# A change to a kernel

A Trainium2 kernel in raw Bass. Each change is traced through the code before it is run; then its result is given, and at the end why.

## The inputs

The reference program's inputs, by name, type and shape:

~~~text
L0_attn_x: float32 [8, 512, 128]
L0_attn_W_in: float32 [4, 128, 776]
L0_attn_conv_w: float32 [4, 512, 4]
L0_attn_conv_b: float32 [4, 512]
L0_attn_dt_bias: float32 [4, 8]
L0_attn_A_log: float32 [4, 8]
L0_attn_D: float32 [4, 8]
L0_attn_gate_norm_w: float32 [4, 256]
L0_attn_W_out: float32 [4, 256, 128]
L0_attn_block_norm_w: float32 [4, 128]
L0_attn_final_norm_w: float32 [128]
L0_ffn_norm_weight: float32 [128]
L0_ffn_router_w: float32 [8, 128]
L0_ffn_sw1: float32 [128, 512]
L0_ffn_sb1: float32 [512]
L0_ffn_sw2: float32 [512, 128]
L0_ffn_sb2: float32 [128]
L0_ffn_ew1: float32 [8, 128, 512]
L0_ffn_eb1: float32 [8, 512]
L0_ffn_ew2: float32 [8, 512, 128]
L0_ffn_eb2: float32 [8, 128]
L0_c: float32 [8, 128]
L0_wmod: float32 [128, 768]
~~~

## The kernel

This version passes the check below. Parts that the changes do not touch are left out, as marked.

~~~python
import concourse.bass as bass
from concourse import mybir
from contextlib import ExitStack
F32 = mybir.dt.float32
BF16 = mybir.dt.bfloat16
F32R = mybir.dt.float32r
ACT = mybir.ActivationFunctionType
ALU = mybir.AluOpType
AX = mybir.AxisListType
P = 128
NB, L, DM = 8, 512, 128
NL, DI, NH, HD, DS = 4, 256, 8, 32, 128
CH = 128
NC = L // CH
# ... lines 15 to 18 left out
NPAR = 60
NX = NE + 1
HT = HE // P
F_B1, F_B2, F_NW, F_FW, F_RW = 0, NX * HT, NX * HT + NX, NX * HT + NX + 1, NX * HT + NX + 2
NPAR2 = F_RW + NE
K_ID, K_MASK, K_SEL, K_SELX = 0, 128, 640, 1664
K_SELD, K_M1, K_M2, K_EPS5, K_EPS8, K_TRI = 1920, 1952, 1953, 1954, 1955, 1956
# ... lines 26 to 32 stand in the diff
TW = 512
NT = 2 * NB * L // TW + NE - 1
ROW = DM + 2
# ... lines 36 to 39 left out
def wait(eng, sem, value):
    if isinstance(value, int) and value <= 0:
        return
    eng.wait_ge(sem, value)
def build(nc, x, w_in, w_out, par, cst, c_t, wmod, par2, w1, w2, out):
    ctx = ExitStack()
    with ctx:
        scope = [ctx]
        def sb(name, cols, dt=F32, parts=P):
            return scope[0].enter_context(nc.sbuf_tensor(name, [parts, cols], dt))
        def sem(name):
            return ctx.enter_context(nc.semaphore(name))
        bank = [ctx.enter_context(nc.psum_tensor(f"bank{i}", [P, 512], F32)) for i in range(8)]
# ... lines 53 to 55 left out
        CST = sb("CST", NCST)
        MOD = sb("MOD", 48)
        ident = CST[:, K_ID:K_ID + P]
# ... lines 59 to 66 stand in the diff
        PAR2 = sb("PAR2", NPAR2)
        RW = sb("RW", HE)
        WS = sb("WS", 2 * HE, F32R)
# ... lines 70 to 89 left out
        nselb = sb("nselb", 1024, BF16)
        WA = [sb(f"WA{t}", P) for t in range(6)]
        WDT = sb("WDT", 32)
        WO_raw = sb("WO_raw", 2 * DM)
# ... lines 94 to 100 stand in the diff
        ecs, wdec, spend = sb("ecs", P), sb("wdec", P), sb("spend", 32, BF16)
        PC, P4 = sb("PC", P, BF16), sb("P4", L, BF16, parts=32)
        DTW, dec = sb("DTW", 2 * P + 32), sb("dec", 32)
        xtok = [sb(f"xtok{c}", 384) for c in range(NC)]
        dtx = [sb(f"dtx{c}", DI) for c in range(NC)]
        xw = [sb(f"xw{c}", DI) for c in range(NC - 1)]
        E = [sb(f"E{g}", 512) for g in range(2)]
        M = [sb(f"M{i}", 512) for i in range(4)]
        S = [None] + [sb(f"S{c}", DI) for c in range(1, NC)]
        E2 = [sb(f"E2_{t}", 384) for t in range(2)]
        zs = sb("zs", 2 * 2 * L)
# ... lines 112 to 134 left out
        TM = sb("TM", 2 * NT, I32)
# ... lines 136 to 150 left out
        s_x = [sem(f"x{q}_in") for q in range(4)]
        s_cst, s_par, s_mod = sem("cst_in"), sem("par_in"), sem("mod_in")
        const_v, const_p = sem("const_v"), sem("const_p")
        bn_v, rstd_a, xn_v, xt_mm, xt_ev = sem("bn_v"), sem("rstd_a"), sem("xn_v"), sem("xt_mm"), sem("xt_ev")
        xr_mm = sem("xr_mm")
        cs_a, mod_mm, mod_v = sem("cs_a"), sem("mod_mm"), sem("mod_v")
        wa = [sem(f"wa{t}") for t in range(6)]
        zc_a, dec_a = sem("zc_a"), sem("dec_a")
        tap_v = [sem(f"tap{t}_v") for t in range(4)]
# ... lines 160 to 166 stand in the diff
        sq_a, ss_mm, ry_a, out_mm, o_v = sem("sq_a"), sem("ss_mm"), sem("ry_a"), sem("out_mm"), sem("o_v")
        s_ffw, s_out = sem("ffw_in"), sem("out_done")
        setup_v = sem("setup_v")
        raw_in, split_p, unit_out, pad_out = [sem(n) for n in ("raw_in", "split_p", "unit_out", "pad_out")]
        padt_p, iota_p = sem("padt_p"), sem("iota_p")
        s1_a, s1_v, fms_mm, mean_mm = sem("s1_a"), sem("s1_v"), sem("fms_mm"), sem("mean_mm")
        s2_a, var_mm, nrm_v, mod2_v, msm_mm = sem("s2_a"), sem("var_mm"), sem("nrm_v"), sem("mod2_v"), sem("msm_mm")
        n_v, nh_a, nl_v, lg_mm, ex_a = [sem(n) for n in ("n_v", "nh_a", "nl_v", "lg_mm", "ex_a")]
        tx_mm, stage_a, dest_p, rt_v, pos_mm = [sem(n) for n in ("tx_mm", "stage_a", "dest_p", "rt_v", "pos_mm")]
        xs_out = [sem(f"xs{c}_out") for c in range(8)]
        u_mm, r_a, hh_v, hl_v, dn_mm, es_a = [sem(n) for n in ("u_mm", "r_a", "hh_v", "hl_v", "dn_mm", "es_a")]
        fo_v, bt_mm, base_a, map_v, dg_v, gb_mm, gb_a = [sem(n) for n in ("fo_v", "bt_mm", "base_a", "map_v", "dg_v", "gb_mm", "gb_a")]
        xr_in = [sem(f"xr{i}_in") for i in range(XD)]
        w1_in, w2_in = [sem(f"w1{i}_in") for i in range(2)], [sem(f"w2{i}_in") for i in range(2)]
        xt2_mm, xh_a, xl_v, yt_mm, y_v = [sem(n) for n in ("xt2_mm", "xh_a", "xl_v", "yt_mm", "y_v")]
        rs_out = [sem(f"rs{c}_out") for c in range(8)]
        ra_in = [sem(f"ra{b}_in") for b in range(NB)]
        fin_sum, fin_gb, fin_o = sem("fin_sum"), sem("fin_gb"), sem("fin_o")
# ... lines 185 to 214 left out
        def _(sp):
# ... lines 216 to 221 left out
            sp.dma_start(CST[:, :], cst).then_inc(s_cst, 16)
# ... lines 223 to 236 left out
            def body(k, A, B, C, N, W=None):
                if W:
# ... lines 239 to 241 left out
                    sp.dma_start(RW[:, :], src[:, bass.ds(col, HE)]).then_inc(raw_in, 16)
# ... lines 243 to 249 left out
                for t in range(6):
                    if N:
                        wait(sp, pj_mm, 6 * k + t + 1)
                        sp.dma_start(WA[t][:, :], rows(w_in, at[t], P)).then_inc(wa[t], 16)
                if A:
                    if B:
                        wait(sp, d_mm, 8 * k)
                    wait(sp, part_p, 4 * k + 4)
                    sp.dma_start(PC[:, :], p2[:, :]).then_inc(p4_in, 16)
                    for c in range(1, NC):
                        sp.dma_start(P4[:, c * CH:(c + 1) * CH], p2[32 * c:32 * c + 32, :]).then_inc(p4_in, 16)
                if W == "up" or W == "down":
                    first = sp.snap((k - 3) * P)
                    wait(sp, split_p, 2 * k)
                    sp.dma_start(WD[bass.ds(first, P), 0:2 * HE], WS[:, :].bitcast(F32)).then_inc(unit_out, 16)
                    sp.wait_ge(padt_p, 2)
                    for half in range(2):
                        slot = sp.snap((k - 3) * 2048 + half * 1024)
                        sp.dma_start(XS[bass.ds(slot, 1024), :].rearrange("(p n) d -> p (n d)", p=P),
                                     PADT[:, :]).then_inc(pad_out, 16)
            steps_with_weights(sp, body)
            def load_slots(i):
                row = sp.value_load(TM[0:1, i:i + 1], min_val=0, max_val=SLOTS - TW)
                if i >= XD:
                    returned(sp, i - XD)
                sp.dma_start(XR[i % XD][:, :], XS[bass.ds(row, TW), :].rearrange("(p n) d -> p (n d)", p=P)).then_inc(xr_in[i % XD], 16)
            def load_up(i):
# ... lines 277 to 279 left out
                sp.dma_start(W1B[i % 2][:, 0:2 * HE + HT].bitcast(F32), WD[bass.ds(unit, P), 0:2 * HE + HT]).then_inc(w1_in[i % 2], 16)
            def load_down(i):
# ... lines 282 to 284 left out
                sp.dma_start(W2B[i % 2][:, 0:2 * HE + 1].bitcast(F32), WD[bass.ds(unit + NE * P, P), 0:2 * HE + 1]).then_inc(w2_in[i % 2], 16)
# ... lines 286 to 313 left out
        def _(pe):
            mm = nc.tensor.matmul
# ... lines 316 to 337 left out
            pe.wait_ge(const_v, 2)
            pe.wait_ge(sqh_a, 1)
            mm(bank[0][:, :], mean128[:, :], sqh[:, :], start=True, stop=True).then_inc(ms_mm, 1)
# ... lines 341 to 343 left out
            def square_mean_of_h(n):
# ... lines 345 to 349 left out
                mm(first_bank(n)[:, :], mean128[:, :], sqf[0][:, :], start=True, stop=True).then_inc(fms_mm, 1)
            def mean(n):
                wait(pe, s1_v, 3 * n + 2)
                wait(pe, s1_a, 3 * n + 2)
                mm(first_bank(n)[:, :], mean128[:, :], xT[:, n * L:(n + 1) * L], start=True, stop=True).then_inc(mean_mm, 1)
            def variance(n):
# ... lines 356 to 359 left out
                mm(second_bank(n)[:, :], mean128[:, :], sqf[own_set(n)][:, :], start=True, stop=True).then_inc(var_mm, 1)
            def square_mean_of_m(n):
                wait(pe, s2_a, 6 * n + 4)
                mm(second_bank(n)[:, :], mean128[:, :], sqf[own_set(n)][:, :], start=True, stop=True).then_inc(msm_mm, 1)
# ... lines 364 to 369 left out
            def body(k, A, B, C, N):
                j, i2 = k - 1, k - 2
                if B and not A:
                    wait(pe, dta_a, 5 * STEPS)
# ... lines 374 to 383 left out
                def project(t):
                    wait(pe, wa[t], 16 * (k + 1))
                    wait(pe, tap_v[t - 2], 4 * (k + 1))
                    mm(bank[t % 2][:, :], WA[t][:, :], hn[:, :], start=True, stop=True).then_inc(pj_mm, 1)
                def square_mean():
# ... lines 389 to 394 left out
                    mm(bank[6][:, :], mean256[:, :], sqy[1][:, :], start=False, stop=True).then_inc(ss_mm, 1)
                def project_out():
# ... lines 397 to 399 left out
                    mm(bank[7][:, :], WO[:, 0:DM], y2[0][:, :], start=True, stop=False)
                    mm(bank[7][:, :], WO[:, DM:2 * DM], y2[1][:, :], start=False, stop=True).then_inc(out_mm, 1)
                def turn(c):
                    if c == 0:
                        if A:
                            wait(pe, up_a, k + 1)
# ... lines 406 to 413 left out
                    for n, t in enumerate((X0, X1, TB)):
                        ins = nc.tensor.transpose(bank[TURN_BANK[c]][:, n * P:(n + 1) * P],
                                                  xbc[t][:, c * CH:(c + 1) * CH], ident)
                    ins.then_inc(t_mm, 1)
                def decays(n):
                    pair, g = 2 * (n // 2), n % 2
                    for b in range(2):
                        if n:
                            wait(pe, e_a, 8 * j + 2 * n + b - 1)
                        else:
# ... lines 424 to 435 stand in the diff
                            q = 32 * (pair + b)
                            ins = mm(bank[2 + b][:, n4 * P:(n4 + 1) * P], selb[q:q + 32, hh * P:(hh + 1) * P],
                                     PC[q:q + 32, :], start=False, stop=(n4 == 3), tile_position=(q, 0))
                            if n4 == 3:
                                ins.then_inc(d_mm, 1)
                def within(c):
                    wait(pe, m_v, 8 * j + 4 * (c // 2) + 3 + c % 2)
# ... lines 443 to 448 left out
                    for hh in range(NH):
                        q = 32 * (hh % 4)
                        ins = mm(bank[6 + hh // 4][q:q + 32, c * CH:(c + 1) * CH], dtx[c][:, hh * HD:(hh + 1) * HD],
                                 M[2 * (hh // 4) + c % 2][:, (hh % 4) * CH:(hh % 4 + 1) * CH], start=True, stop=True,
                                 tile_position=(0, q))
                    ins.then_inc(y_mm, 1)
                if B:
                    decays(0)
                    wait(pe, silu_a, 6 * j + 6)
                    wait(pe, s_v, 5 * j)
                    for c in range(NC):
                        cs = slice(c * CH, (c + 1) * CH)
                        ins = mm(bank[5][:, cs], xbc[TB][:, cs], xbc[TC][:, cs], start=True, stop=True)
                    ins.then_inc(g_mm, 1)
# ... lines 463 to 470 left out
                def rows_of_heads(t):
# ... lines 472 to 475 left out
                    mm(bank[4][:, 128:512], selxb[0:32, t * P:(t + 1) * P], P4[:, 128:512],
# ... lines 477 to 497 left out
                    decays(3)
                if B and not A:
# ... lines 500 to 515 stand in the diff
                        wait(pe, s1_a, 2)
                    nc.tensor.transpose(bank[0][:, 0:P], dt_[:, :], ident)
                    nc.tensor.transpose(bank[0][:, P:2 * P], wdec[:, :], ident)
                    mm(bank[0][:, 2 * P:2 * P + 32], onesb[:, :], spend[:, :], start=True, stop=True).then_inc(tr_mm, 1)
                if B:
# ... lines 521 to 523 left out
                    mm(bank[4][:, 0:DI], xtok[0][:, 256:384], xw[0][:, :], start=True, stop=True)
                    mm(bank[4][:, DI:2 * DI], xtok[1][:, 256:384], xw[1][:, :], start=True, stop=True).then_inc(st_mm, 1)
                    wait(pe, m_v, 8 * j + 8)
                    wait(pe, px_p, 7 * j + 6)
                    mm(bank[5][:, 0:DI], xtok[2][:, 256:384], xw[2][:, :], start=True, stop=True).then_inc(st_mm, 1)
                if B:
                    within(3)
# ... lines 531 to 537 stand in the diff
                    for t in range(2):
                        wait(pe, e_a, 8 * j + 7 + t)
                        for c in range(1, NC):
                            cs = slice(c * CH, (c + 1) * CH)
                            ins = mm(bank[2 + t][:, cs], S[c][:, t * P:(t + 1) * P], xbc[TC][:, cs], start=True, stop=True)
# ... lines 543 to 545 left out
            def project_early(n, t):
                wait(pe, wa[t], 16 * (n + 1))
                wait(pe, hn_v, n + 1)
                mm(bank[t][:, :], WA[t][:, :], hn[:, :], start=True, stop=True).then_inc(pj_mm, 1)
            pe.wait_ge(rb_a, 1)
# ... lines 551 to 557 stand in the diff
                hi, lo = w[:, t * P:(t + 1) * P], w[:, HE + t * P:HE + (t + 1) * P]
                mm(bank[t][:, :], hi, xh, start=True, stop=False)
                mm(bank[t][:, :], lo, xh, start=False, stop=False)
                mm(bank[t][:, :], hi, xl, start=False, stop=True).then_inc(u_mm, 1)
            def down(q, t, w):
# ... lines 563 to 567 left out
                mm(dst[:, :], hi, hH[t][:, :], start=(t == 0), stop=False)
                mm(dst[:, :], lo, hH[t][:, :], start=False, stop=False)
                wait(pe, hl_v, HT * q + t + 1)
                mm(dst[:, :], hi, hL[t][:, :], start=False, stop=(t == HT - 1)).then_inc(dn_mm, 1)
            def turn_tokens(n):
# ... lines 573 to 577 left out
                for c in range(4):
                    ins = nc.tensor.transpose(bank[7][:, c * P:(c + 1) * P], nT[n % 2][:, c * P:(c + 1) * P], ident)
# ... lines 580 to 668 left out
            for g in range(2):
                mm(bank[g][:, :], ones_row[:, :], DG[:, g * 512:(g + 1) * 512], start=True, stop=True).then_inc(gb_mm, 1)
# ... lines 671 to 675 left out
        def _(act):
            f = nc.scalar.activation
            act.wait_ge(s_mod, 32)
            f(cS[:, :], cT[:, :], ACT.Silu).then_inc(cs_a, 1)
# ... lines 680 to 684 left out
            def take_input(first, last):
                with act.Fori(first, last) as i:
                    for odd in range(2):
                        b = 2 * i + odd
                        act.wait_ge(xr_mm, b + 1)
                        f(xT[:, bass.ds(act.snap(b * L), L)], bank[2 * odd + 1][:, :], ACT.Copy).then_inc(xt_ev, 1)
# ... lines 691 to 696 left out
            def modulate_input(b, odd):
                act.wait_ge(xt_mm, b + 1)
                f(h[:, bass.ds(act.snap(b * L), L)], bank[2 + 4 * odd][:, :], ACT.Identity, scale=MOD[:, bass.ds(b + 8, 1)],
                  bias=MOD[:, bass.ds(b, 1)]).then_inc(hup, 1)
            def norm_square(n):
                wait(act, dt_mm, n)
                f(WDT[:, :], PAR[:, bass.ds(n // NB * NPAR + C_WDT, 32)], ACT.Copy).then_inc(wdt_a, 1)
                wait(act, hup, n + 1)
                wait(act, ms_mm, n)
                f(sqh[:, :], h[:, bass.ds(n % NB * L, L)], ACT.Square).then_inc(sqh_a, 1)
# ... lines 707 to 767 left out
            def halve(n):
                wait(act, n_v, n + 1)
                wait(act, u_mm, HT * (n - 1))
                f(nH[:, (n % 2) * L:(n % 2 + 1) * L], nT[n % 2][:, :], ACT.Copy).then_inc(nh_a, 1)
# ... lines 772 to 775 left out
            def body(k, A, B, C, N):
                j, i2 = k - 1, k - 2
                def decay_exp(i):
                    wait(act, d_mm, 8 * j + i + 1)
                    wait(act, m_v, 8 * j + i - 1)
                    f(E[i % 2][:, :], bank[2 + i % 2][:, :], ACT.Exp).then_inc(e_a, 1)
# ... lines 782 to 786 left out
                def tap(t):
                    wait(act, pj_mm, 6 * k + t + 1)
                    wait(act, silu_a, 6 * (k - 1) + SILU_TURN[t] + 1)
                    f(cv[t][:, :], bank[t % 2][:, :], ACT.Identity, scale=PAR[:, bass.ds(pk + C_CW + 4 * t + 3, 1)],
                      bias=PAR[:, bass.ds(pk + C_CB + t, 1)]).then_inc(tap_v[t], 1)
                def turned(c):
# ... lines 793 to 796 left out
                    f(xtok[c][:, :], bank[TURN_BANK[c]][:, 0:384], ACT.Copy).then_inc(t_ev, 1)
                nc.scalar.preload_act_table_set(EXPLN)
                if A:
                    pk = act.snap(k // NB * NPAR)
                    wait(act, dt_mm, k + 1)
                    dtb = PAR[:, bass.ds(pk + C_DTB, 1)]
                    f(ax[:, :], bank[4][:, 0:CH], ACT.Abs, bias=dtb).then_inc(dta_a, 1)
                    f(u[:, :], bank[4][:, 0:CH], ACT.Relu, bias=dtb).then_inc(up_a, 1)
                if B:
                    decay_exp(0)
                if A:
                    wait(act, dta_a, 5 * k + 1)
                    f(ex[:, :], ax[:, :], ACT.Exp, scale=-1.0).then_inc(dta_a, 1)
                if B:
                    decay_exp(1)
                if A:
                    wait(act, dta_a, 5 * k + 2)
                    f(ln1[:, :], ex[:, :], ACT.Ln, bias=1.0).then_inc(dta_a, 1)
# ... lines 815 to 819 left out
                if C:
                    for t in range(2):
                        wait(act, fin_p, 4 * i2 + 2 + 2 * t)
                        wait(act, ss_mm, i2)
                        f(sqy[t][:, :], y2[t][:, :], ACT.Square).then_inc(sq_a, 1)
# ... lines 825 to 831 stand in the diff
                    turned(3)
                if A:
# ... lines 834 to 845 left out
                    root_h(1)
                    square_x(1)
# ... lines 848 to 854 stand in the diff
                elif A:
                    square_h(0)
# ... lines 857 to 862 left out
                if B and not A:
                    square_m(0)
# ... lines 865 to 871 stand in the diff
                    wait(act, out_mm, j)
                    gw = act.snap(j // NB * NPAR + C_GW)
                    for t in range(2):
                        f(WO[:, t * DM:(t + 1) * DM], WO_raw[:, t * DM:(t + 1) * DM], ACT.Copy,
                          scale=PAR[:, bass.ds(gw + t, 1)]).then_inc(wos_a, 1)
# ... lines 877 to 885 left out
                if B and not A:
                    root_m(0)
# ... lines 888 to 895 stand in the diff
                    f(DTW[:, :], bank[0][:, 0:288], ACT.Copy).then_inc(dta_a, 1)
                if A:
                    def silu(t):
# ... lines 899 to 901 left out
                        elif t == TC:
                            wait(act, yi_mm, 2 * k)
# ... lines 904 to 915 stand in the diff
            def relu(q, t, bias):
                wait(act, u_mm, HT * q + t + 1)
# ... lines 918 to 926 left out
            def put_tokens(n):
# ... lines 928 to 930 left out
                for part in range(2):
                    f(rows[:, :, part, 0:DM], bank[7][:, :].rearrange("p (s d) -> p s d", s=4), ACT.Copy).then_inc(stage_a, 1)
            def keep_base(n):
                wait(act, bt_mm, n + 1)
                f(h[:, n * L:(n + 1) * L], bank[7][:, :], ACT.Copy).then_inc(base_a, 1)
# ... lines 936 to 961 left out
            def high_slots(i):
                wait(act, xt2_mm, i + 1)
                wait(act, u_mm, HT * (NB + i - 1))
                f(nH[:, (i % 2) * L:(i % 2 + 1) * L], bank[7][:, :], ACT.Copy).then_inc(xh_a, 1)
# ... lines 966 to 981 left out
            for g in range(2):
                wait(act, gb_mm, g + 1)
                f(gbB[:, g * 512:(g + 1) * 512], bank[g][:, :], ACT.Copy).then_inc(gb_a, 1)
# ... lines 985 to 988 left out
        def _(dve):
            tt, ts, stt = nc.vector.tensor_tensor, nc.vector.tensor_scalar, nc.vector.scalar_tensor_tensor
            cp = nc.vector.tensor_copy
            nc.vector.memset(mean128[:, :], 1.0 / DM).then_inc(const_v, 1)
            nc.vector.memset(mean256[:, :], 1.0 / DI).then_inc(const_v, 1)
            nc.vector.memset(ones_row[:, :], 1.0).then_inc(const_v, 1)
            nc.vector.memset(onesb[:, :], 1.0).then_inc(const_v, 1)
# ... lines 996 to 1004 left out
            cp(MOD[:, :], bank[4][:, 0:48]).then_inc(mod_v, 1)
# ... lines 1006 to 1010 left out
            ts(m3[:, :, 1, :], m3[:, :, 1, :], 1.0, None, ALU.add).then_inc(mod_v, 1)
            ts(g2, m3[:, :, 2, :], 0.0, 2.0, ALU.is_ge, ALU.mult).then_inc(mod_v, 1)
            dve.wait_ge(mod_v, 3)
            ts(g2, g2, -1.0, None, ALU.add).then_inc(mod_v, 1)
# ... lines 1015 to 1017 left out
            stt(out=m3[:, :, 2, :], in0=m3[:, :, 2, :], scalar=0.25, in1=g2, op0=ALU.max, op1=ALU.mult).then_inc(mod_v, 1)
# ... lines 1019 to 1036 left out
            def add_mamba(n):
# ... lines 1038 to 1045 left out
                tt(xb, nT[n % 2][:, :], xb, ALU.add).then_inc(s1_v, 1)
# ... lines 1047 to 1050 left out
            def modulate(n):
# ... lines 1052 to 1056 left out
                ts(m, m, MOD[:, n + 32:n + 33], MOD[:, n + 24:n + 25], ALU.mult, ALU.add).then_inc(mod2_v, 1)
            def scale(n):
# ... lines 1059 to 1061 left out
                stt(out=m, in0=m, scalar=PAR2[:, F_NW:F_NW + 1], in1=rf[own_set(n)][:, :], op0=ALU.mult, op1=ALU.mult).then_inc(n_v, 1)
# ... lines 1063 to 1097 left out
            def slot(n):
# ... lines 1099 to 1101 left out
                r(tt(four(pos), bank[7][:, 0:32].rearrange("p (s e) -> p s e", s=4),
                     run[:, :].unsqueeze(1).to_broadcast([P, 4, NE]), ALU.add), n, 16)
                r(tt(twice(sel), twice(oh), pos[:, :].unsqueeze(1).to_broadcast([P, 2, 32]), ALU.mult), n, 17)
                r(nc.vector.tensor_reduce(idf[:, :], sel[:, :].rearrange("p (q e) -> p q e", e=NE), AX.X, ALU.add), n, 18)
                r(cp(IDX[n % 2][:, :], idf[:, :]), n)
                r(tt(run[:, :], run[:, :], bank[7][:, 32:40], ALU.add), n, 20)
            def gate():
                dve.wait_ge(s_ffw, 16)
                tt(gaf[:, :], MOD[:, 16:24], PAR2[:, F_FW:F_FW + 1].to_broadcast([P, NB]), ALU.mult).then_inc(setup_v, 1)
                dve.wait_ge(setup_v, 1)
            def body(k, A, B, C, N):
# ... lines 1113 to 1115 left out
                def tap(t, s):
                    cw = pk + C_CW + 4 * t
                    src = bank[t % 2]
                    if s == 0:
                        wait(dve, pj_mm, 6 * k + t + 1)
                        wait(dve, silu_a, 6 * (k - 1) + SILU_TURN[t] + 1)
                        ts(cv[t][:, :], src[:, :], PAR[:, bass.ds(cw + 3, 1)], PAR[:, bass.ds(pk + C_CB + t, 1)],
                           ALU.mult, ALU.add).then_inc(tap_v[t], 1)
                    else:
# ... lines 1125 to 1150 stand in the diff
                def scale_out():
                    wait(dve, out_mm, i2 + 1)
                    wait(dve, ry_a, 2 * i2 + 2)
# ... lines 1154 to 1157 left out
                if A:
# ... lines 1159 to 1161 left out
                    tap(0, 2)
                    tap(1, 1)
# ... lines 1164 to 1172 stand in the diff
                    centre(0)
                if A:
# ... lines 1175 to 1190 left out
                    modulate(0)
                if A:
# ... lines 1193 to 1199 stand in the diff
                if A:
                    tap(3, 3)
# ... lines 1202 to 1209 left out
                if B:
                    wait(dve, st_mm, 2 * j + 1)
                    wait(dve, yi_mm, 2 * j)
                    cp(S[1][:, :], bank[4][:, 0:DI]).then_inc(s_v, 1)
                    wait(dve, dec_a, j + 1)
                    for c in range(2, NC):
                        wait(dve, s_v, 5 * j + 2 * c - 3)
                        tt(stmp[:, :].rearrange("p (h d) -> p h d", h=NH), S[c - 1][:, :].rearrange("p (h d) -> p h d", h=NH),
                           dec[:, (c - 1) * NH:c * NH].unsqueeze(2).to_broadcast([P, NH, HD]), ALU.mult).then_inc(s_v, 1)
# ... lines 1219 to 1222 left out
                        tt(S[c][:, :], stmp[:, :], new, ALU.add).then_inc(s_v, 1)
# ... lines 1224 to 1226 left out
                    for t in range(2):
                        if t == 0:
                            wait(dve, y_mm, 4 * j + 4)
                        wait(dve, fin_p, 4 * j - 2 + 2 * t)
                        stt(out=yt[t][:, :], in0=xbc[t][:, :], scalar=PAR[:, bass.ds(pj + C_D + t, 1)],
                            in1=bank[6 + t][:, :], op0=ALU.mult, op1=ALU.add).then_inc(fin_v, 1)
# ... lines 1233 to 1236 left out
            def norm_apply(n):
                wait(dve, rb_a, 2 * n + 2)
                wait(dve, pj_mm, 6 * n)
                stt(out=hn[:, :], in0=h[:, bass.ds(n % NB * L, L)], scalar=PAR[:, bass.ds(n // NB * NPAR + C_BNW, 1)],
# ... lines 1241 to 1248 stand in the diff
            def halves(q, t):
                wait(dve, r_a, HT * q + t + 1)
                wait(dve, dn_mm, HT * (q - 1) + t + 1)
                cp(hH[t][:, :], hr[t][:, :]).then_inc(hh_v, 1)
                wait(dve, hh_v, HT * q + t + 1)
                tt(hL[t][:, :], hr[t][:, :], hH[t][:, :].bitcast(F32), ALU.subtract).then_inc(hl_v, 1)
            def add_shared(n):
                xb = xT[:, n * L:(n + 1) * L]
                wait(dve, es_a, n + 1)
                stt(out=xb, in0=es[:, :], scalar=MOD[:, 40 + n:41 + n], in1=xb, op0=ALU.mult, op1=ALU.add).then_inc(fo_v, 1)
# ... lines 1259 to 1297 left out
            def gates():
                for b in range(NB):
                    ts(DG[:, b * DM:(b + 1) * DM], ident, MOD[:, 40 + b:41 + b], None, ALU.mult).then_inc(dg_v, 1)
# ... lines 1301 to 1322 left out
            stt(out=utb[:, :], in0=CST[:, K_MASK:K_MASK + P], scalar=0.0, in1=ident, op0=ALU.is_ge, op1=ALU.subtract).then_inc(setup_v, 1)
            nc.vector.memset(m40[:, :], 0.0).then_inc(setup_v, 1)
            dve.wait_ge(iota_p, 3)
            cp(run[:, :], first_slot[:, :]).then_inc(setup_v, 1)
# ... lines 1327 to 1334 left out
            for b in range(NB):
                ab = RA[b][:, :].rearrange("p (s d) -> p s d", s=4)
                dve.wait_ge(ra_in[b], 32)
                tt(RA[b][:, :], RA[b][:, :], RB[b][:, :], ALU.add).then_inc(fin_sum, 1)
                wait(dve, fin_sum, b + 1)
                tt(ab, ab, gbB[:, b * DM:(b + 1) * DM].unsqueeze(1).to_broadcast([P, 4, DM]), ALU.mult).then_inc(fin_gb, 1)
                wait(dve, fin_gb, b + 1)
                tt(RA[b][:, :], RA[b][:, :], h[:, b * L:(b + 1) * L], ALU.add).then_inc(fin_o, 1)
        @block.gpsimd
        def _(pool):
            tt = nc.gpsimd.tensor_tensor
            nc.gpsimd.memset(PADT[:, :], 0.0).then_inc(padt_p, 1)
            pool.wait_ge(padt_p, 1)
            nc.gpsimd.iota(PADT[:, :].bitcast(I32).rearrange("p (n d) -> p n d", d=ROW)[:, :, ROW - 1], pattern=[[0, 8]], base=PAD,
# ... lines 1349 to 1354 stand in the diff
                        xv = xtok[c][:, 0:DI].rearrange("p (h d) -> p h d", h=NH)
                        wait(pool, t_ev, 4 * j + c + 1)
                        wait(pool, y_mm, 4 * j - 3 + c)
                        tt(dtx[c][:, :].rearrange("p (h d) -> p h d", h=NH), xv,
                           DTW[:, 32 * c:32 * c + NH].unsqueeze(2).to_broadcast([P, NH, HD]), ALU.mult).then_inc(px_p, 1)
                        if c < NC - 1:
                            if c == 0:
                                wait(pool, st_mm, 2 * j)
                            tt(xw[c][:, :].rearrange("p (h d) -> p h d", h=NH), xv,
# ... lines 1364 to 1370 stand in the diff
                    wait(pool, part_p, 4 * k + 2)
                    tt(p1[:, :], r1[:, :], CST[:, K_M2:K_M2 + 1].to_broadcast([P, CH]), ALU.mult).then_inc(part_p, 1)
# ... lines 1373 to 1378 stand in the diff
                    if W != "shared":
                        wait(pool, unit_out, 16 * (k - 1))
                    tt(dst[:, 0:HE], RW[:, :], ones_row[:, 0:1].to_broadcast([P, HE]), ALU.mult).then_inc(split_p, 1)
                    wait(pool, split_p, 2 * k - 1)
                    tt(dst[:, HE:2 * HE], RW[:, :], dst[:, 0:HE].bitcast(F32), ALU.subtract).then_inc(split_p, 1)
                if C:
                    hb = h[:, bass.ds(i2 % NB * L, L)]
                    wait(pool, o_v, i2 + 1)
                    tt(hb, hb, o_sb[:, :], ALU.add).then_inc(hup, 1)
                if B:
                    for t in range(2):
# ... lines 1390 to 1396 stand in the diff
            exact = dict(allow_small_or_imprecise_dtypes=True)
            nc.gpsimd.iota(first_slot[:, :], pattern=[[CAP, NE]], base=0, channel_multiplier=0, **exact).then_inc(iota_p, 1)
# ... lines 1399 to 1401 left out
            for n in range(NB):
# ... lines 1403 to 1408 left out
                for c in range(8):
                    s_, k_ = c // 2, c % 2
                    wait(pool, xs_out[c], 16 * n)
                    nc.gpsimd.indirect_dma_start(XS[:, :], bass.IndirectOffsetOnAxis(ap=IDX[n % 2][:, 4 * k_ + s_:4 * k_ + s_ + 1], axis=0),
                                                 stage[n % 2][:, c * ROW:(c + 1) * ROW], None).then_inc(xs_out[c], 16)
            for i in range(NT):
                pool.wait_ge(y_v, i + 1)
                for c in range(4):
                    wait(pool, rs_out[4 * (i % 2) + c], 16 * (i // 2))
                    nc.gpsimd.indirect_dma_start(
                        RS[:, :],
                        bass.IndirectOffsetOnAxis(ap=XR[i % XD][:, (c + 1) * ROW - 1:(c + 1) * ROW].bitcast(I32), axis=0),
                        y[i % 2][:, c * DM:(c + 1) * DM], None, bounds_check=2 * CAP - 1, oob_is_err=False).then_inc(rs_out[4 * (i % 2) + c], 16)
def constants():
    import numpy as np
    c = np.zeros((P, NCST), np.float32)
    p, t = np.arange(P)[:, None], np.arange(P)[None, :]
    c[:, K_ID:K_ID + P] = p == t
    c[:, K_MASK:K_MASK + 512] = np.tile(np.where(t >= p, 0.0, -1e30), (1, 4))
    row, head = p % 32, p % 8
    used = row < 24
    c[:, K_SEL:K_SEL + 1024] = used & (head == np.arange(1024)[None, :] // P)
    c[:, K_SELX:K_SELX + 256] = used & (head == np.arange(256)[None, :] // HD)
    q = np.arange(32)[None, :]
    c[:, K_SELD:K_SELD + 32] = used & (head == q % 8) & (p // 32 == q // 8)
    c[:, K_M1] = -(row[:, 0] >= 8).astype(np.float32)
    c[:, K_M2] = -(row[:, 0] >= 16).astype(np.float32)
    c[:, K_EPS5], c[:, K_EPS8] = 1e-5, 1e-8
    e = np.arange(64)[None, :]
    c[:, K_TRI:K_TRI + 64] = (e % 8) < (e // 8)
    return c
def parameters(v):
    import numpy as np
    out = np.zeros((P, NL, NPAR), np.float32)
    w_dt = v["L0_attn_W_in"][:, :, 768:776]
    for part in range(3):
        out[:, :, C_WDT + 8 * part:C_WDT + 8 * part + 8] = w_dt.transpose(1, 0, 2)
        for c in range(NC):
# ... lines 1447 to 1453 left out
    out[:, :, C_D:C_D + 2] = np.repeat(v["L0_attn_D"], HD, axis=1).reshape(NL, 2, P).transpose(2, 0, 1)
# ... lines 1455 to 1497 left out
~~~

## The check

Each version is built for the chip and then run in the instruction-level simulator with its race detector on. The run must end, and the outputs must be finite and agree with the reference within bounds. A version can fail by a data race, a semaphore race, a deadlock, NaN or inf, wrong values, a read of memory that it has not written, or a refusal by the build. The simulator fills memory that was never written with NaN and refuses most reads of bytes that still belong to an earlier tile.

## Change 1, to the kernel above

~~~diff
--- before.py
+++ after.py
@@ -26,7 +26,7 @@
 NCST = K_TRI + 64
 W_COL = [DI, DI + P, 2 * DI, 2 * DI + DS, 0, P]
 X0, X1, TB, TC = 0, 1, 2, 3
-SILU_TURN = [3, 4, 0, 5]
+SILU_TURN = [3, 4, 1, 5]
 I32 = mybir.dt.int32
 CAP = NB * L
 SLOTS = NE * CAP
@@ -59,8 +59,8 @@
         eps5, eps8 = CST[:, K_EPS5:K_EPS5 + 1], CST[:, K_EPS8:K_EPS8 + 1]
         mean128 = sb("mean128", P)
         mean256 = sb("mean256", P)
-        idb, onesb = sb("idb", P, BF16), sb("onesb", P, BF16)
-        maskb = sb("maskb", P, BF16)
+        onesb = sb("onesb", P, BF16)
+        causal = sb("causal", P)
         selb = sb("selb", 1024, BF16)
         selxb = sb("selxb", 256, BF16)
         ones_row = sb("ones_row", P)
@@ -94,7 +94,7 @@
         sqh, lnm, rB, hn = sb("sqh", L), sb("lnm", L), sb("rB", L), sb("hn", L)
         cv = [sb(f"cv{t}", L) for t in range(4)]
         xbc = [sb(f"xbc{t}", L) for t in range(4)]
-        zraw = [sb(f"zraw{t}", L) for t in range(2)]
+        zraw = sb("zraw", 2 * L)[:, 0:L]
         u, ax, ex, ln1 = sb("u", P), sb("ax", P), sb("ex", P), sb("ln1", P)
         dt_, dA, cum, r1 = sb("dt_", P), sb("dA", P), sb("cum", P), sb("r1", P)
         p0, p1, p2 = sb("p0", P, BF16), sb("p1", P, BF16), sb("p2", P, BF16)
@@ -160,7 +160,8 @@
         s_wo, p4_in = sem("wo_in"), sem("p4_in")
         wdt_a, hup, sqh_a, ms_mm, rb_a, hn_v = sem("wdt_a"), sem("hup"), sem("sqh_a"), sem("ms_mm"), sem("rb_a"), sem("hn_v")
         dt_mm, pj_mm, silu_a, dtc_v, dta_a, tr_mm = sem("dt_mm"), sem("pj_mm"), sem("silu_a"), sem("dtc_v"), sem("dta_a"), sem("tr_mm")
-        up_a, da_a, part_p = sem("up_a"), sem("da_a"), sem("part_p")
+        up_a, da_a, part_p, step_p = sem("up_a"), sem("da_a"), sem("part_p"), sem("step_p")
+        g_v = sem("g_v")
         g_mm, t_mm, t_ev, d_mm, e_a, m_v, y_mm = sem("g_mm"), sem("t_mm"), sem("t_ev"), sem("d_mm"), sem("e_a"), sem("m_v"), sem("y_mm")
         px_p, st_mm, s_v, e2_mm, e2_a, yi_mm = sem("px_p"), sem("st_mm"), sem("s_v"), sem("e2_mm"), sem("e2_a"), sem("yi_mm")
         fin_v, fin_p, wos_a = sem("fin_v"), sem("fin_p"), sem("wos_a")
@@ -424,12 +425,9 @@
                             if b == 0:
                                 wait(pe, p4_in, 64 * (j + 1))
                             wait(pe, fin_v, 4 * j - 1 + b)
-                        mm(bank[2 + b][:, :].rearrange("p (n t) -> p n t", n=4), idb[:, :],
-                           maskb[:, :].unsqueeze(1).to_broadcast([P, 4, P]), start=True, stop=False)
-                    for b in range(2):
                         q = 32 * (pair + b)
                         mm(bank[2 + b][:, :], PC[q:q + 32, :], nselb[q:q + 32, g * 512:(g + 1) * 512],
-                           start=False, stop=False, tile_position=(q, 0))
+                           start=True, stop=False, tile_position=(q, 0))
                     for n4 in range(4):
                         hh = 4 * g + n4
                         for b in range(2):
@@ -500,16 +498,17 @@
                     square_mean_of_m(0)
                 if N:
                     wait(pe, sqh_a, k + 2)
-                    wait(pe, zc_a, 2 * k + 1)
+                    wait(pe, zc_a, k + 1)
                     mm(bank[0][:, :], mean128[:, :], sqh[:, :], start=True, stop=True).then_inc(ms_mm, 1)
                 elif A:
-                    wait(pe, zc_a, 2 * k + 1)
+                    wait(pe, zc_a, k + 1)
                     square_mean_of_h(0)
                 if B:
                     within(1)
                 if A:
                     project(5)
-                    wait(pe, dtc_v, 4 * k + 4)
+                    wait(pe, dtc_v, 2 * k + 2)
+                    wait(pe, step_p, 2 * k + 2)
                     if N:
                         wait(pe, rb_a, 2 * k + 3)
                     else:
@@ -531,7 +530,7 @@
                 if N:
                     wait(pe, dta_a, 5 * k + 5)
                     project_early(k + 1, 0)
-                    wait(pe, zc_a, 2 * k + 2)
+                    wait(pe, silu_a, 6 * k + 1)
                     project_early(k + 1, 1)
                 if B:
                     wait(pe, s_v, 5 * j + 5)
@@ -551,7 +550,7 @@
             pe.wait_ge(xt_ev, NB)
             project_early(0, 0)
             project_early(0, 1)
-            pe.wait_ge(const_v, 9)
+            pe.wait_ge(const_v, 8)
             pe.wait_ge(hup, NB)
             def up(q, t, w, xh, xl):
                 wait(pe, r_a, HT * (q - 1) + t + 1)
@@ -825,7 +824,7 @@
                 if C and not B:
                     square_h(1)
                 if A:
-                    wait(act, dtc_v, 4 * k + 1)
+                    wait(act, step_p, 2 * k + 1)
                     f(dA[:, :], dt_[:, :], ACT.Copy, scale=PAR[:, bass.ds(pk + C_NA, 1)]).then_inc(da_a, 1)
                 if B:
                     decay_exp(2)
@@ -848,7 +847,7 @@
                 if B and not A:
                     root_x(0)
                 if A:
-                    wait(act, dtc_v, 4 * k + 2)
+                    wait(act, dtc_v, 2 * k + 1)
                     f(ecs[:, :], cum[:, :], ACT.Exp, scale=-1.0, bias=cum[:, CH - 1:CH]).then_inc(dta_a, 1)
                 if N:
                     norm_square(k + 1)
@@ -865,7 +864,7 @@
                 if A:
                     wait(act, silu_a, 6 * k)
                     wait(act, pj_mm, 6 * k + 5)
-                    f(zraw[0][:, :], bank[0][:, :], ACT.Copy).then_inc(zc_a, 1)
+                    f(zraw[:, :], bank[0][:, :], ACT.Copy).then_inc(zc_a, 1)
                 if B:
                     row_exp(1)
                     wait(act, s_wo, 16 * (j + 1))
@@ -888,8 +887,6 @@
                     halve(0)
                     exp_logits(0)
                 if A:
-                    wait(act, pj_mm, 6 * k + 6)
-                    f(zraw[1][:, :], bank[1][:, :], ACT.Copy).then_inc(zc_a, 1)
                     wait(act, tr_mm, k + 1)
                     wait(act, px_p, 7 * k)
                     wait(act, dec_a, k)
@@ -904,12 +901,12 @@
                         else:
                             wait(act, fin_v, 4 * (k - 1) + 1 + t)
                         f(xbc[t][:, :], cv[t][:, :], ACT.Silu).then_inc(silu_a, 1)
+                    wait(act, pj_mm, 6 * k + 6)
+                    wait(act, fin_p, 4 * (k - 1))
+                    f(zs[:, bass.ds((k % 2) * 2 * L + L, L)], bank[1][:, :], ACT.Silu).then_inc(silu_a, 1)
                     silu(TB)
-                    for t in range(2):
-                        if t == 0:
-                            wait(act, zc_a, 2 * k + 2)
-                        wait(act, fin_p, 4 * (k - 1))
-                        f(zs[:, bass.ds((k % 2) * 2 * L + t * L, L)], zraw[t][:, :], ACT.Silu).then_inc(silu_a, 1)
+                    wait(act, zc_a, k + 1)
+                    f(zs[:, bass.ds((k % 2) * 2 * L, L)], zraw[:, :], ACT.Silu).then_inc(silu_a, 1)
                     silu(X0)
                     silu(X1)
                     silu(TC)
@@ -1125,26 +1122,23 @@
                         wait(dve, tap_v[t], 4 * k + s)
                         stt(out=cv[t][:, s:L], in0=src[:, 0:L - s], scalar=PAR[:, bass.ds(cw + 3 - s, 1)],
                             in1=cv[t][:, s:L], op0=ALU.mult, op1=ALU.add).then_inc(tap_v[t], 1)
+                def causal_products():
+                    g = bank[5][:, :].rearrange("p (c t) -> p c t", c=NC)
+                    wait(dve, g_mm, j + 1)
+                    tt(g, g, causal[:, :].unsqueeze(1).to_broadcast([P, NC, CH]), ALU.mult).then_inc(g_v, 1)
                 def apply_decay(i):
                     c = 2 * (i // 4) + i % 2
                     wait(dve, e_a, 8 * j + i + 1)
                     if i == 0:
-                        wait(dve, g_mm, j + 1)
+                        wait(dve, g_v, j + 1)
                     wait(dve, y_mm, 4 * j + c - 1)
-                    tt(M[i % 4][:, :].rearrange("p (n t) -> p n t", n=4),
-                       E[i % 2][:, :].rearrange("p (n t) -> p n t", n=4),
-                       bank[5][:, c * CH:(c + 1) * CH].unsqueeze(1).to_broadcast([P, 4, CH]),
-                       ALU.mult).then_inc(m_v, 1)
-                def softplus():
-                    wait(dve, dta_a, 5 * k + 3)
-                    wait(dve, tr_mm, k)
-                    tt(dt_[:, :], u[:, :], ln1[:, :], ALU.add).then_inc(dtc_v, 1)
+                    stt(out=M[i % 4][:, :].rearrange("p (n t) -> p n t", n=4),
+                        in0=E[i % 2][:, :].rearrange("p (n t) -> p n t", n=4), scalar=1.0,
+                        in1=bank[5][:, c * CH:(c + 1) * CH].unsqueeze(1).to_broadcast([P, 4, CH]),
+                        op0=ALU.min, op1=ALU.mult).then_inc(m_v, 1)
                 def running_sum():
                     wait(dve, da_a, k + 1)
                     nc.vector.tensor_tensor_scan(cum[:, :], ones_row[:, :], dA[:, :], 0.0, ALU.mult, ALU.add).then_inc(dtc_v, 1)
-                def decay_to_end():
-                    wait(dve, dta_a, 5 * k + 4)
-                    tt(wdec[:, :], dt_[:, :], ecs[:, :], ALU.mult).then_inc(dtc_v, 1)
                 def chunk_decay():
                     wait(dve, part_p, 4 * k + 4)
                     ts(spend[:, :], CST[:, K_SELD:K_SELD + 32], p2[:, CH - 1:CH], None, ALU.mult).then_inc(dtc_v, 1)
@@ -1164,9 +1158,8 @@
                     tap(0, 3)
                     tap(1, 2)
                 if B:
+                    causal_products()
                     apply_decay(0)
-                if A:
-                    softplus()
                 if B:
                     apply_decay(1)
                 if B and not A:
@@ -1193,7 +1186,6 @@
                     tap(2, 3)
                     tap(3, 1)
                     tap(3, 2)
-                    decay_to_end()
                     chunk_decay()
                 if B:
                     apply_decay(4)
@@ -1241,8 +1233,7 @@
                     in1=rB[:, :], op0=ALU.mult, op1=ALU.mult).then_inc(hn_v, 1)
             norm_apply(0)
             dve.wait_ge(s_cst, 16)
-            cp(idb[:, :], ident).then_inc(const_v, 1)
-            cp(maskb[:, :], CST[:, K_MASK:K_MASK + P]).then_inc(const_v, 1)
+            ts(causal[:, :], CST[:, K_MASK:K_MASK + P], 0.0, None, ALU.is_ge).then_inc(const_v, 1)
             cp(selb[:, :], CST[:, K_SEL:K_SEL + 1024]).then_inc(const_v, 1)
             ts(nselb[:, :], CST[:, K_SEL:K_SEL + 1024], -1.0, None, ALU.mult).then_inc(const_v, 1)
             cp(selxb[:, :], CST[:, K_SELX:K_SELX + 256]).then_inc(const_v, 1)
@@ -1349,6 +1340,10 @@
                            channel_multiplier=0).then_inc(padt_p, 1)
             def body(k, A, B, C, N, W=None):
                 j, i2 = k - 1, k - 2
+                if A:
+                    wait(pool, dta_a, 5 * k + 3)
+                    wait(pool, tr_mm, k)
+                    tt(dt_[:, :], u[:, :], ln1[:, :], ALU.add).then_inc(step_p, 1)
                 if B:
                     wait(pool, dta_a, 5 * j + 5)
                     for c in range(NC):
@@ -1364,7 +1359,7 @@
                                DTW[:, P + 32 * c:P + 32 * c + NH].unsqueeze(2).to_broadcast([P, NH, HD]),
                                ALU.mult).then_inc(px_p, 1)
                 if A:
-                    wait(pool, dtc_v, 4 * k + 2)
+                    wait(pool, dtc_v, 2 * k + 1)
                     tt(p0[:, :], cum[:, :], CST[:, K_M1:K_M1 + 1].to_broadcast([P, CH]), ALU.mult).then_inc(part_p, 1)
                     wait(pool, part_p, 4 * k + 1)
                     tt(r1[:, :], cum[:, :], p0[:, :], ALU.add).then_inc(part_p, 1)
@@ -1373,6 +1368,8 @@
                     wait(pool, part_p, 4 * k + 3)
                     wait(pool, p4_in, 64 * k)
                     tt(p2[:, :], r1[:, :], p1[:, :], ALU.add).then_inc(part_p, 1)
+                    wait(pool, dta_a, 5 * k + 4)
+                    tt(wdec[:, :], dt_[:, :], ecs[:, :], ALU.mult).then_inc(step_p, 1)
                 if W:
                     dst = SW[k - 1] if W == "shared" else WS
                     wait(pool, raw_in, 16 * k)
@@ -1390,7 +1387,7 @@
                         wait(pool, fin_v, 4 * j + 3 + t)
                         tt(yt[t][:, 128:512], yt[t][:, 128:512], ti[t][:, :], ALU.add).then_inc(fin_p, 1)
                         wait(pool, fin_p, 4 * j + 1 + 2 * t)
-                        wait(pool, silu_a, 6 * j + 2 + t)
+                        wait(pool, silu_a, 6 * j + 3)
                         wait(pool, out_mm, j)
                         tt(y2[t][:, :], yt[t][:, :], zs[:, bass.ds((j % 2) * 2 * L + t * L, L)], ALU.mult).then_inc(fin_p, 1)
             steps_with_weights(pool, body)
~~~

### Trace

1. The hunks in order.
- `SILU_TURN[2]` goes from 0 to 1.
- `idb` and `maskb` go, and `causal` (fp32, 128 columns) comes.
- `zraw` becomes one AP of L columns.
- Semaphores `step_p` and `g_v` are added.
- `decays` loses the mask matmul into banks 2 and 3, and the `nselb` matmul takes `start=True`.
- PE waits on `zc_a`, `dtc_v`, `step_p`, `silu_a` and `const_v` get new numbers.
- ACT waits for dA and ecs change. The bank 1 copy goes, and Silu reads bank 1 directly, first of the six.
- DVE gains `causal_products` on bank 5, `apply_decay` becomes a min/mult `stt`, and softplus and `decay_to_end` leave.
- Pool gains the `dt_` add and the `wdec` product, and its waits on `dtc_v` and `silu_a` change.

2. Silu numbering. The order per step is now z1, TB, z0, X0, X1, TC, giving 6k+1 to 6k+6. Turns X0=3, X1=4, TB=1, TC=5 agree with the new list. For k=1, the tap on `cv[TB]` waits for 6·0+1+1=2, the second increment, which is TB of step 0. Pool's y2 reads both halves of `zs`: z1 is at 6j+1 and z0 at 6j+3, and `wait(pool, silu_a, 6 * j + 3)` covers both.

3. Is `zs` overwritten too early? Slot k%2 was last read for j=k-2, whose four `fin_p` increments end at 4(k-1). z1 now carries `wait(act, fin_p, 4 * (k - 1))`, and z0 follows on the same FIFO queue. Both writes are covered.

4. Bank 1. project(5) is pj_mm 6k+6, which z1 waits for. The next writer is `project_early(k+1, 1)`, and it waits for silu_a 6k+1, which is z1. At k=0 that is 1. In the last A step (no N) the DTW copy no longer follows the bank 1 read, so `wait(pe, dta_a, 5*STEPS)` no longer proves bank 1 free. Does PE write bank 1 before that read ends? `first_bank(0)` looks like bank 0, since `square_mean_of_h(0)` is guarded by the zc_a wait. `square_mean_of_m` waits on `s2_a`, and the names suggest that variance waits on ACT squares too. Those ACT instructions stand behind z1 in ACT's FIFO. In the B body, `wait(pe, silu_a, 6 * j + 6)` also stands right after decays(0). Lines 356-359 and 374-383 are left out; nothing printed writes bank 1 in the gap.

5. `zc_a` now counts one per step, and all three printed waits use k+1. `zraw` is rewritten only after `silu_a, 6 * k`, which covers the previous z0 at 6(k-1)+3. Slicing a tensor into an AP and slicing that again is what `xb` in `normalise` already does.

6. `dtc_v` now has running_sum at 2k+1 and chunk_decay at 2k+2. ecs and p0 wait for 2k+1, and the PE transposes for 2k+2. `step_p` has `dt_` at 2k+1 and `wdec` at 2k+2; dA waits for the first, PE for the second. For k=0 these are 1 and 2, for k=31 63 and 64. The numbers agree.

7. `dt_` on Pool. It reads u and ln1 after dta_a 5k+3, which is the Ln. The old `dt_` was read by PE, covered by tr_mm k, and by dA and `wdec`, both of which precede that tr_mm through da_a→scan→dtc_v and through step_p. ACT rewrites u in the next body after having waited for step_p 2k+1 at dA. No reader is left exposed.

8. `wdec` reads `dt_`, written by an earlier Pool instruction. The Trainium skill's Bass rules and its GPSIMD page warn that program order alone does not order the Q7 cores. Here `wait(pool, dta_a, 5 * k + 4)` is met by ecs, which follows dtc_v 2k+1, da_a and step_p 2k+1, so the producer has completed. Old `wdec` was transposed by tr_mm k, already waited for. ecs of the next step lies behind DTW's wait for tr_mm k+1, after step_p 2k+2.

9. Deadlock through Pool's new first wait? Pool body k cannot reach its dtx work until Ln of step k. ACT reaches Ln after decay_exp(0) and (1), which need only `decays(0)`, m_v up to 8j and dt_mm k+1. `decays(0)` waits for p4_in 64(j+1) and fin_v up to 4j, all from body k-1. `turn(0)`, which feeds dtx through t_ev, already waits for up_a k+1, so dt_mm precedes it. Nothing before Ln needs px_p of step j. Pool body k-1 must end first; its waits (fin_v 4j+4 of its own j, out_mm, o_v, raw_in) come from body k-1 or earlier. For PE's new wait on silu_a 6k+1 the added dependence is fin_p 4(k-1), again Pool body k-1. No cycle appears.

10. `decays`. The first matmul into each bank is now `nselb`, K=32 at row q, M=128 and 512 columns, `start=True`. By the PSUM page it clears the bits of the whole bank on all four quadrants and overwrites; the four later matmuls add on disjoint columns. Both row tiles into one bank use the same q, and a change of q comes with n, behind an e_a wait. The p4_in, fin_v and e_a waits still stand before the first write of each b.

11. Mask values. Bank 5 holds B_s·C_t with s on partitions, and `causal` is 1 where t>=p, as K_MASK gives 0 there. So the product is zero for t<s. The exponent there is now positive and E may be large or even inf; `op0=ALU.min` against 1.0 gives at most 1, and 1·0 is 0. For t>=s the exponent is at most rounding above 0, so the clamp changes nothing material. Whether the simulator objects to an inf in E is not stated; the check names outputs, and inf never reaches M.

12. Bank 5 accesses. `causal_products` waits for g_mm j+1 and writes fp32 in place, with one PSUM and one SBUF input, which is legal. `apply_decay(0)` waits for g_v j+1, closing the same-engine read-after-write that the VectorE page warns of. Later applies stand behind it on DVE. PE's next printed write, the state of chunk 2, waits for m_v 8j+8. The `stt` has one PSUM input and 3-D patterns.

13. Constants. Four memsets plus causal, selb, nselb and selxb make 8, matching `const_v, 8`; the old nine matched nine. DVE's later read of `causal` follows const_v→PE→g_mm. Bytes: 512 removed and 512 added, with `zraw` unchanged at 4 KiB. Two more semaphores leave the total under the 256 on the core, of which some are reserved.

14. Weighing. Every renumbered wait agrees with its new increments, and each moved operation keeps ordered writers and readers. The riskiest new access is the direct Silu read of bank 1, closed by `wait(pe, silu_a, 6 * k + 1)` with N and by silu_a 6j+6 afterwards. What remains uncertain is unseen lines around the last step and a possible inf in E. The forecast is a pass.

Verdict before the run: it passes the check (chance of passing: 82 in 100).

### Result

The version produced NaN or inf.

~~~text
NonfiniteError: dt.float32@bank2_set:[[512, 128], [1, 512]]_acted has 1815 nonfinite elements, 2.76947021484375%
~~~

## Trying a fix

Step 11 left open whether the simulator objects to an inf in `E`. It does: `bank2_set`, `_acted`, is `bank[2]` going through `ACT.Exp` in `decay_exp`, and the 1815 elements are overflows. DVE's `min` comes too late; the exponent must be bounded by 0 before `Exp`.

~~~diff
--- before.py
+++ after.py
@@ -162,5 +162,5 @@
         dt_mm, pj_mm, silu_a, dtc_v, dta_a, tr_mm = sem("dt_mm"), sem("pj_mm"), sem("silu_a"), sem("dtc_v"), sem("dta_a"), sem("tr_mm")
         up_a, da_a, part_p, step_p = sem("up_a"), sem("da_a"), sem("part_p"), sem("step_p")
-        g_v = sem("g_v")
+        g_v, clip_a = sem("g_v"), sem("clip_a")
         g_mm, t_mm, t_ev, d_mm, e_a, m_v, y_mm = sem("g_mm"), sem("t_mm"), sem("t_ev"), sem("d_mm"), sem("e_a"), sem("m_v"), sem("y_mm")
         px_p, st_mm, s_v, e2_mm, e2_a, yi_mm = sem("px_p"), sem("st_mm"), sem("s_v"), sem("e2_mm"), sem("e2_a"), sem("yi_mm")
@@ -778,5 +778,7 @@
                     wait(act, d_mm, 8 * j + i + 1)
                     wait(act, m_v, 8 * j + i - 1)
-                    f(E[i % 2][:, :], bank[2 + i % 2][:, :], ACT.Exp).then_inc(e_a, 1)
+                    f(E[i % 2][:, :], bank[2 + i % 2][:, :], ACT.Relu, scale=-1.0).then_inc(clip_a, 1)
+                    wait(act, clip_a, 8 * j + i + 1)
+                    f(E[i % 2][:, :], E[i % 2][:, :], ACT.Exp, scale=-1.0).then_inc(e_a, 1)
                 def row_exp(t):
                     wait(act, e2_mm, 2 * j + 1 + t)
~~~

Relu of the negated exponent, negated again, is min(x, 0), so `Exp` gives at most about 1 in both banks, and the causal side keeps its value. `clip_a` rises eight times per step like `e_a`, and its wait orders the in-place read. `e_a` still follows the bank read, so PE's waits hold. `E` is guarded by the old `m_v` wait. No space is added. Left-out lines or another hidden fault remain the risk. Chance of passing: 85 in 100.

The patched version passed the check.

The run confirms that bounding what `Exp` reads clears the fault; the patched version was not run on a chip. The bound need not be 0, as the try put it: any bound from 0 up to safely below about 88.7 keeps `Exp` finite, and the later min and mask do the rest. The patch cures it for banks 2 and 3 alike, since both pass through `decay_exp`. The change's mask on bank 5 stays whole. Given up is one more ScalarE pass and one more wait per decay. DVE's `op0=ALU.min` now only trims rounding above 1; no run tested dropping it.

## Why change 1 failed

The check's own text decides the case: it lists "NaN or inf" as a fault and does not limit that to outputs. Before the change, the `idb`/`maskb` matmul put -1e30 wherever t<s before `Exp`. Without it, cum[t]-cum[s] is positive there, and fp32 exp overflows above about 88.7.

A chip would probably not be harmed: by the code's arithmetic, min(inf, 1)=1 and 1·0=0. This was not run.

The trace in hindsight. Step 11 reached the place and turned away. It wrote "E may be large or even inf", then "the check names outputs, and inf never reaches M", and closed the suspicion on the value of M and on a misreading of the check. That inf never reaches M holds; that the check names only outputs does not, since its list of faults has "NaN or inf" without that limit. The check's text was reason enough to treat an overflowing `Exp` as a likely failure.

The step also never estimated the exponent. The scan accumulates `dt_` times the `C_NA` column over 128 steps, and the difference can span almost the whole chunk, so passing 88 is plausible. Step 10 checked the removal of the mask matmul only for PSUM bits and waits. Step 14 named "a possible inf in E" and still forecast a pass. The patched version keeps the mask where the change put it and adds the bound that step 11 lacked.

To carry over. When a mask moves from before an Exp to after it, bound the exponent in the half that was masked: a later min and a zero factor can save the product, but the Exp's own output may already be inf, and this check counts that.
